# A change to a kernel

A Trainium2 kernel in raw Bass. Each change is traced through the code before it is run; then its result is given, and at the end why.

## The inputs

From the reference program:

~~~python
kernel_name = 'mk_gps_d2_gnn_r16_f355c3'
~~~

The reference program's inputs, by name, type and shape:

~~~text
x: float32 [625, 768]
src: int32 [10000]
dst: int32 [10000]
edge_type_3: int32 [10000]
node_type_3: int32 [625]
L0_gnn_node_emb: float32 [3, 128]
L0_gnn_w_rel1: float32 [3, 896, 896]
L0_gnn_w_root1: float32 [896, 896]
L0_gnn_b1: float32 [896]
L0_gnn_w_rel2: float32 [3, 896, 768]
L0_gnn_w_root2: float32 [896, 768]
L0_gnn_b2: float32 [768]
L0_gnn_w_rel3: float32 [3, 768, 768]
L0_gnn_w_root3: float32 [768, 768]
L0_gnn_b3: float32 [768]
L0_mix_W_qkv: float32 [768, 2304]
L0_mix_b_qkv: float32 [2304]
L0_mix_W_proj: float32 [768, 768]
L0_mix_b_proj: float32 [768]
L0_mix_random_features: float32 [256, 64]
L0_ffn_w_fc: float32 [192, 768]
L0_ffn_b_fc: float32 [192]
L0_ffn_w_proj: float32 [768, 192]
L0_ffn_b_proj: float32 [768]
L0_ffn_alpha_e: float32 [3]
L0_ffn_alpha_r: float32 [3]
L1_gnn_W: float32 [768, 768]
L1_gnn_b: float32 [768]
L1_mix_W_qkv: float32 [768, 2304]
L1_mix_W_proj: float32 [768, 768]
L1_mix_b_proj: float32 [768]
L1_mix_gamma: float32 [768]
L1_mix_beta: float32 [768]
L1_mix_random_features: float32 [256, 64]
L1_ffn_Wg_s: float32 [1, 768, 1536]
L1_ffn_Wu_s: float32 [1, 768, 1536]
L1_ffn_Wd_s: float32 [1, 1536, 768]
L1_ffn_Wg_r: float32 [8, 768, 1536]
L1_ffn_Wu_r: float32 [8, 768, 1536]
L1_ffn_Wd_r: float32 [8, 1536, 768]
L1_ffn_W_router: float32 [768, 8]
L1_ffn_expert_bias: float32 [8]
~~~

## The kernel

This version passes the check below. Parts that the changes do not touch are left out, as marked.

~~~python
from contextlib import ExitStack
import numpy as np
import concourse.bass as bass
from concourse import mybir
F32 = mybir.dt.float32
F32R = mybir.dt.float32r
BF16 = mybir.dt.bfloat16
F16 = mybir.dt.float16
I32 = mybir.dt.int32
U32 = mybir.dt.uint32
ALU = mybir.AluOpType
ACT = mybir.ActivationFunctionType
AX = mybir.AxisListType
P = 128
NODES = 625
TT = (NODES + P - 1) // P
TS = [min(P, NODES - P * t) for t in range(TT)]
ROWS = [(t, 0, P) for t in range(TT - 1)] + [(TT - 1, 0, 112), (TT - 1, 112, TS[TT - 1])]
HN = 314
NT = 2 * HN
# ... lines 21 to 28 left out
RELS = 3
HEADS = 12
PAIRS = HEADS // 2
DH = 64
VW = 2 * DH + 2
MF = 256
# ... lines 35 to 40 left out
RING_SLOTS = 2
def weight_view(w):
    return w.rearrange("(k p) n -> p k n", p=P)
class Ring:
    def __init__(self, k):
        self.one = k.one[:]
        self.raw = k.sb("ring_raw", [P, RING_SLOTS, WE_GNN], F32)
        self.hi = k.sb("ring_hi", [P, RING_SLOTS, WE_GNN], F32R)
# ... lines 49 to 55 left out
class Stream:
# ... lines 57 to 63 left out
    def views(self, n):
        kt, cols, _ = self.chunks[n]
        slot = (self.base + n) % RING_SLOTS
        return [b[:, slot, 0:kt * cols].rearrange("p (k c) -> p k c", c=cols) for b in (self.ring.hi, self.ring.lo)]
# ... lines 68 to 73 left out
    for c0, c1, src in parts:
        sp.dma_start(dst[:, :, c0:c1], src).then_inc(ring.loaded[g % RING_SLOTS], 16)
def split_chunk(pool, st, n):
    g, ring = st.base + n, st.ring
    size = st.chunks[n][0] * st.chunks[n][1]
    raw, hi, lo = [b[:, g % RING_SLOTS, 0:size] for b in (ring.raw, ring.hi, ring.lo)]
    pool.wait_ge(ring.loaded[g % RING_SLOTS], ring.landed(g))
    pool.tensor_tensor(hi, raw, ring.one.broadcast_to([P, size]), ALU.mult).then_inc(ring.hi_done, 1)
    pool.wait_ge(ring.hi_done, g + 1)
    pool.tensor_tensor(lo, raw, hi.bitcast(F32), ALU.subtract).then_inc(ring.lo_done, 1)
# ... lines 84 to 104 left out
def attend_chunks(w_qkv):
    pw = weight_view(w_qkv)
    chunks = {}
    for c, n in enumerate(V_CHUNK):
        chunks[n] = (KD, 256, [(0, 256, pw[:, :, 2 * D + c * 256:2 * D + (c + 1) * 256])])
    for p, n in enumerate(PAIR_CHUNK):
# ... lines 111 to 120 left out
def split_product(pe, out, lhs, rhs, first, last):
    for i, (a, b) in enumerate(((0, 0), (0, 1), (1, 0))):
        mm = pe.matmul(out, lhs[a], rhs[b], start=(first and i == 0), stop=(last and i == 2))
    return mm
def split_product_wide(pe, bank_pair, lhs, rhs, first, last):
    for i, (a, b) in enumerate(((0, 0), (0, 1), (1, 0))):
        for h in range(2):
            mm = pe.matmul(bank_pair[:, h, 0:HN], lhs[a], rhs(b, h),
                           start=(first and i == 0), stop=(last and i == 2))
    return mm
def halves(t):
    return t.rearrange("p (h n) -> p h n", h=2)
# ... lines 133 to 146 left out
        bank = k.banks[2 * (t % 2) + j // 4]
        mm = pe.transpose(bank[:, (j % 4) * P:(j % 4) * P + ts], src[0:ts, j * P:(j + 1) * P], k.ident[0:ts, 0:ts])
    return mm
def to_feature_major_act(act, k, dst, t, turned, hi_done):
    act.wait_ge(turned, t + 1)
    for b, (j0, j1) in enumerate(((0, 4), (4, KD))):
        src = k.banks[2 * (t % 2) + b][:, 0:(j1 - j0) * P].rearrange("p (j n) -> p j n", n=P)[:, :, 0:TS[t]]
        act.activation(dst[:, j0:j1, 0, t * P:t * P + TS[t]], src, ACT.Copy).then_inc(hi_done, 1)
def to_feature_major_dve(dve, k, dst, t, hi_done, lo_done):
    dve.wait_ge(hi_done, 2 * t + 2)
    for b, (j0, j1) in enumerate(((0, 4), (4, KD))):
        src = k.banks[2 * (t % 2) + b][:, 0:(j1 - j0) * P].rearrange("p (j n) -> p j n", n=P)[:, :, 0:TS[t]]
        ins = dve.tensor_tensor(dst[:, j0:j1, 1, t * P:t * P + TS[t]], src,
                                dst[:, j0:j1, 0, t * P:t * P + TS[t]].bitcast(F32), ALU.subtract)
# ... lines 161 to 168 left out
def phase_norm(k, name, keep=False):
    with ExitStack() as ctx:
# ... lines 171 to 180 left out
        def _(dve):
# ... lines 182 to 184 left out
            for t in range(TT):
# ... lines 186 to 188 left out
                dve.tensor_scalar(xn[0:ts, t % slots, :], k.x[0:ts, t, :], k.mv[0:ts, t, 0:1], k.rstd[0:ts, t:t + 1],
                                  ALU.subtract, ALU.mult).then_inc(s["xn_ready"], 1)
# ... lines 191 to 212 left out
    dve.wait_ge(s["root_ready"], 1)
    link(dve.reciprocal(k.rstd[:], k.root[:]))
    link(dve.tensor_tensor(k.tmp5[:], k.rstd[:], k.rstd[:], ALU.mult))
    link(dve.tensor_tensor(k.tmp5[:], k.tmp5[:], k.ve[:], ALU.mult))
    link(dve.tensor_scalar(k.tmp5[:], k.tmp5[:], -0.5, 1.5, ALU.mult, ALU.add))
    link(dve.tensor_tensor(k.rstd[:], k.rstd[:], k.tmp5[:], ALU.mult))
def phase_attend(k, name, second, b_qkv, rf):
    FUNC = ACT.Exp if second else ACT.Relu
    KV_SCALE = 1.0 / MF if second else 1.0 / (DH * MF)
    with ExitStack() as ctx:
        k.begin(ctx)
        st = k.streams[name]
        vt = k.sb(f"{name}_v", [P, TT, HEADS, VW], F32R)
        early = k.a[:].rearrange("p t d -> p (t d)")
        vf = early[:, 0:512].rearrange("p (a n) -> p a n", a=2)
        rff = early[:, 512:1024]
        rfin = early[:, 1024:1024 + 2 * DH].rearrange("p (a d) -> p a d", a=2)
        qk = k.sb(f"{name}_qk", [P, 2, 2, NT], F32R)
        phik = k.sb(f"{name}_phik", [P, TT, 2, 512], F32R)
        phiq = k.sb(f"{name}_phiq", [P, 4, 2, NT], F32R)
        at_f = feature_major(k.a)
        kv = k.sb(f"{name}_kv", [P, 2, 4, P], F32R)
        kvf = k.sb(f"{name}_kvf", [P, 4, P], F32)
        kvt = k.sb(f"{name}_kvt", [P, 4, DH], F32)
        rfbd = k.sb(f"{name}_rfbd", [P, 2, 512], F32R)
        if second:
            scratch = k.x[:].rearrange("p t d -> p (t d)")
            pf = scratch[:, 0:2 * NT].rearrange("p (a n) -> p a n", a=2)
            sqf = scratch[:, 2 * NT:4 * NT].rearrange("p (a n) -> p a n", a=2)
            den = scratch[:, 4 * NT:5 * NT]
            sq = k.sb(f"{name}_sq", [P, 2, 2, NT], F32R)
            nh = k.sb(f"{name}_nh", [P, 512], F32R)
            tiny = k.sb(f"{name}_tiny", [P, 1], F32)
            k.x_dram = k.nc.dram_tensor("x_dram", (NODES, D), F32).ap()
        else:
            bv = k.sb(f"{name}_bv", [P, D], F32)
            bq = k.sb(f"{name}_bq", [P, 2 * PAIRS], F32)
        s = signals(k, name, (
            "saved", "rf_in", "bias_in", "chain", "ones_set", "rf_turned", "rf_bd", "rf_hi", "rf_ready", "v_mm", "v_f", "v_hi",
            "v_lo", "qk_mm", "qk_hi", "qk_lo", "sq_hi", "sq_lo", "pk_mm", "pk_f", "pk_hi", "pk_lo",
            "pq_mm", "pq_f", "pq_hi", "pq_lo", "kv_mm", "kv_part", "kv_f", "kv_hi", "kv_lo", "at_mm", "den_f", "num_f",
            "at_out"))
        st.freed.update({n: (s["v_mm"], TT * (c + 1)) for c, n in enumerate(V_CHUNK)})
        st.freed.update({n: (s["qk_mm"], 2 * (p + 1)) for p, n in enumerate(PAIR_CHUNK)})
        block = ctx.enter_context(k.nc.Block())
        KEYS, QUERIES = 1, 0
# ... lines 259 to 268 stand in the diff
            return slice(hd * DH, (hd + 1) * DH)
        def other(hd):
            return slice((1 - hd) * DH, (2 - hd) * DH)
        def num_pair(hd):
            return k.pair[0] if hd == 0 else k.pair[3]
        @block.sync
        def _(sp):
            if second:
                for t, r0, r1 in ROWS:
                    sp.dma_start(k.x_dram[t * P + r0:t * P + r1, :], k.x[r0:r1, t, :]).then_inc(s["saved"], 16)
            stream_loads(sp, st)
        @block.gpsimd
        def _(pool):
            k.clear_last(pool)
            def next_split(n):
                pool.wait_ge(*st.freed[n - RING_SLOTS])
                if n < len(st.chunks):
                    split_chunk(pool, st, n)
                else:
                    split_chunk(pool, st.next, n - len(st.chunks))
            def square_low(p):
                for a in (KEYS, QUERIES):
                    pool.wait_ge(s["sq_hi"], qk_count(p, a))
                    if p >= 1:
                        if a == KEYS:
                            pool.wait_ge(s["pk_mm"], TT * p)
                        else:
                            pool.wait_ge(s["pq_mm"], 4 * p)
                    pool.tensor_tensor(sq[:, a, 1, :], sqf[:, a, :], sq[:, a, 0, :].bitcast(F32), ALU.subtract)\
                        .then_inc(s["sq_lo"], 1)
            split_chunk(pool, st, 1)
            next_split(2)
            next_split(3)
            if second:
                square_low(0)
            next_split(4)
            next_split(5)
            for p in range(1, PAIRS):
                if second:
                    square_low(p)
                if p + 5 <= len(st.chunks):
                    next_split(p + 5)
        @block.tensor
        def _(pe):
            def values(c):
                pe.wait_ge(*st.split(V_CHUNK[c]))
                wh = st.views(V_CHUNK[c])
                for t in range(TT):
                    i = c * TT + t
                    if i >= 2:
                        pe.wait_ge(s["v_lo"] if second else s["v_f"], i - 1)
                    for j in range(KD):
                        mm = split_product(pe, k.banks[i % 2][0:TS[t], 0:256],
                                           [k.xt[:, j, a, t * P:t * P + TS[t]] for a in range(2)],
                                           [w[:, j, :] for w in wh], j == 0, j == KD - 1)
                    mm.then_inc(s["v_mm"], 1)
            def project_unit(p, u):
                if p == PAIRS:
                    return
                a, j = (KEYS, QUERIES)[u // KD], u % KD
                n = PAIR_CHUNK[p]
                if u == 0:
                    pe.wait_ge(*st.split(n))
                    if p >= 2:
                        pe.wait_ge(s["kv_f"], p - 1)
                mm = split_product_wide(pe, qk_pair[a], [w[:, j, a * P:(a + 1) * P] for w in st.views(n)],
                                        lambda b, h: k.xt[:, j, b, h * HN:(h + 1) * HN], j == 0, j == KD - 1)
                if j == KD - 1:
                    mm.then_inc(s["qk_mm"], 1)
            def features_k(p):
                pe.wait_ge(s["qk_lo"], qk_count(p, KEYS))
                for t in range(TT):
                    i = p * TT + t
                    if i >= 2:
                        pe.wait_ge(s["pk_hi"] if second else s["pk_lo"], i - 1)
# ... lines 344 to 389 stand in the diff
                    pe.wait_ge(s["sq_hi"] if second else s["qk_lo"], qk_count(p + 1, KEYS))
                elif p >= 1:
                    pe.wait_ge(s["kv_f"], p)
                for m in range(4):
                    hd, e = divmod(m, 2)
                    for t in range(TT):
                        for a in range(2):
                            mm = pe.matmul(kv_bank(hd)[:, e, :], phik[0:TS[t], t, a, m * P:(m + 1) * P],
                                           vt[0:TS[t], t, 2 * p + hd, :], start=(t == 0 and a == 0),
                                           stop=(t == TT - 1 and a == 1))
                mm.then_inc(s["kv_mm"], 1)
            def attend(p):
                pe.wait_ge(s["kv_lo"], p + 1)
                pe.wait_ge(s["pq_lo"], 4 * (p + 1))
                groups = [(num_pair(hd), (2 * hd, 2 * hd + 1)) for hd in (1, 0)] if second else [(k.pair[0], range(4))]
                for pair, features in groups:
                    for m in features:
                        mm = split_product_wide(pe, pair, [kv[:, a, m, :] for a in range(2)],
                                                lambda b, h: phiq[:, m, b, h * HN:(h + 1) * HN],
                                                m == features[0], m == features[-1])
                    mm.then_inc(s["at_mm"], 1)
            values(0)
            values(1)
            pe.wait_ge(s["rf_in"], 16)
            for a in range(2):
                mm = pe.transpose(k.banks[7][0:DH, a * P:(a + 1) * P], rfin[:, a, :], k.ident[:])
            mm.then_inc(s["rf_turned"], 1)
            for u in range(2 * KD):
                project_unit(0, u)
            values(2)
            pe.wait_ge(s["rf_ready"], 1)
            for p in range(PAIRS):
                features_k(p)
                features_q(p)
                keys_values(p)
                for u in range(TT + 4, 2 * KD):
                    project_unit(p + 1, u)
                attend(p)
        @block.scalar
        def _(act):
            act.dma_start(rfin, rf.rearrange("(a p) d -> p a d", p=P)).then_inc(s["rf_in"], 16)
            if not second:
                act.dma_start(bv[:], b_qkv[2 * D:3 * D].partition_broadcast(P)).then_inc(s["bias_in"], 16)
                act.dma_start(bq[:], b_qkv[0:2 * D].rearrange("(j p) -> p j", p=P),
                              allow_slow_non_contiguous=True).then_inc(s["bias_in"], 16)
# ... lines 435 to 442 left out
                    src = vf[0:TS[t], i % 2, :]
                act.activation(dst, src.rearrange("p (h d) -> p h d", d=DH), ACT.Copy).then_inc(s["v_hi"], 1)
            def qk_high(p, a):
                act.wait_ge(s["qk_mm"], qk_count(p, a))
                if p >= 1:
                    if a == KEYS:
                        act.wait_ge(s["pk_mm"], TT * p)
                    else:
                        act.wait_ge(s["pq_mm"], 4 * p)
                src, dst = qk_pair[a][:, :, 0:HN], halves(qk[:, a, 0, :])
                if second:
                    act.activation(dst, src, ACT.Copy).then_inc(s["qk_hi"], 1)
                else:
                    if p == 0 and a == KEYS:
                        act.wait_ge(s["bias_in"], 32)
                    act.activation(dst, src, ACT.Identity, bias=bq[:, a * PAIRS + p:a * PAIRS + p + 1])\
                        .then_inc(s["qk_hi"], 1)
            def squares(p, a):
                src = qk_pair[a][:, :, 0:HN]
                if p == 0:
                    act.wait_ge(s["saved"], 16 * len(ROWS))
                else:
                    act.wait_ge(s["sq_lo"], qk_count(p - 1, a))
                act.wait_ge(s["qk_lo"], qk_count(p, a))
                act.activation(halves(sqf[:, a, :]), src, ACT.Square)
                act.activation(halves(sq[:, a, 0, :]), src, ACT.Square).then_inc(s["sq_hi"], 1)
            for i in range(2 * TT):
                v_high(i)
            act.wait_ge(s["rf_bd"], 1)
            act.activation(rfbd[:, 0, :], rff, ACT.Copy).then_inc(s["rf_hi"], 1)
            qk_high(0, KEYS)
            qk_high(0, QUERIES)
            if second:
                squares(0, KEYS)
                squares(0, QUERIES)
            for i in range(2 * TT, 3 * TT):
                v_high(i)
            for p in range(PAIRS):
                for t in range(TT):
                    i = p * TT + t
                    act.wait_ge(s["pk_mm"], i + 1)
                    if p >= 1 and t == 0:
                        act.wait_ge(s["kv_mm"], p)
                    if second:
                        if t >= 2:
# ... lines 488 to 511 stand in the diff
                    act.wait_ge(s["kv_f"], p)
                for hd in range(2):
                    ins = act.activation(kvt[:, 2 * hd:2 * hd + 2, :], kv_bank(hd)[:, :, DH + 2:VW], ACT.Copy, scale=KV_SCALE)
                ins.then_inc(s["kv_part"], 1)
                act.wait_ge(s["kv_f"], p + 1)
                act.activation(kv[:, 0, :, :], kvf[:], ACT.Copy).then_inc(s["kv_hi"], 1)
                if p + 1 < PAIRS:
                    qk_high(p + 1, QUERIES)
                if second:
                    if p >= 1:
                        act.wait_ge(s["at_out"], p)
                    for n, hd in enumerate((1, 0)):
                        act.wait_ge(s["at_mm"], 2 * p + n + 1)
                        act.activation(halves(den[own(hd), :]), num_pair(hd)[other(hd), :, 0:HN], ACT.Identity,
                                       bias=tiny[other(hd), 0:1]).then_inc(s["den_f"], 1)
                    if p + 1 < PAIRS:
                        squares(p + 1, QUERIES)
                else:
                    act.wait_ge(s["at_mm"], p + 1)
                    act.activation(halves(at_f[:, p, :]), k.pair[0][:, :, 0:HN], ACT.Copy).then_inc(s["at_out"], 1)
        @block.vector
        def _(dve):
            link = Link(dve, s["chain"])
            dve.memset(vt[:, :, :, DH:DH + 2].bitcast(F32), 0.0)
            dve.memset(kvf[:], 0.0)
            if second:
                dve.memset(tiny[:], 1e-6)
                dve.memset(nh[:].bitcast(F32), 0.0)
            link(dve.memset(rff, 0.0))
            ins = dve.memset(vt[:, :, :, DH:DH + 1].bitcast(F32), 1.0)
            if second:
                for hd in range(2):
                    ins = dve.memset(nh[own(hd), hd * MF:(hd + 1) * MF].bitcast(F32), -0.5)
            link(ins)
            if not second:
                dve.wait_ge(s["bias_in"], 32)
            def v_low(i):
                c, t = divmod(i, TT)
                dst = vt[0:TS[t], t, 4 * c:4 * c + 4, DH + 2:VW]
                hi = vt[0:TS[t], t, 4 * c:4 * c + 4, 0:DH].bitcast(F32)
                src = k.banks[i % 2][0:TS[t], 0:256] if second else vf[0:TS[t], i % 2, :]
                dve.wait_ge(s["v_hi"], i + 1)
                dve.tensor_tensor(dst, src.rearrange("p (h d) -> p h d", d=DH), hi, ALU.subtract).then_inc(s["v_lo"], 1)
            def values(c):
                for i in range(c * TT, (c + 1) * TT):
                    t = i - c * TT
                    if not second:
                        dve.wait_ge(s["v_mm"], i + 1)
                        if i >= 2:
                            dve.wait_ge(s["v_lo"], i - 1)
                        dve.tensor_tensor(vf[0:TS[t], i % 2, :], k.banks[i % 2][0:TS[t], 0:256],
                                          bv[0:TS[t], c * 256:(c + 1) * 256], ALU.add).then_inc(s["v_f"], 1)
                        if t >= 1:
                            v_low(i - 1)
                    else:
                        v_low(i)
                if not second:
                    v_low((c + 1) * TT - 1)
            def qk_low(p, a):
                dve.wait_ge(s["qk_hi"], qk_count(p, a))
                src, hi = qk_pair[a][:, :, 0:HN], halves(qk[:, a, 0, :].bitcast(F32))
                if second:
                    ins = dve.tensor_tensor(halves(qk[:, a, 1, :]), src, hi, ALU.subtract)
                else:
                    ins = dve.scalar_tensor_tensor(halves(qk[:, a, 1, :]), src, bq[:, a * PAIRS + p:a * PAIRS + p + 1], hi,
                                                   ALU.add, ALU.subtract)
                ins.then_inc(s["qk_lo"], 1)
            values(0)
            values(1)
            dve.wait_ge(s["rf_turned"], 1)
            for hd in range(2):
                ins = dve.tensor_copy(rff[own(hd), hd * MF:(hd + 1) * MF], k.banks[7][0:DH, 0:MF])
                if hd == 0:
                    link(ins)
            ins.then_inc(s["rf_bd"], 1)
            dve.wait_ge(s["rf_hi"], 1)
            dve.tensor_tensor(rfbd[:, 1, :], rff, rfbd[:, 0, :].bitcast(F32), ALU.subtract).then_inc(s["rf_ready"], 1)
            qk_low(0, KEYS)
            qk_low(0, QUERIES)
            values(2)
            for p in range(PAIRS):
                for t in range(TT):
                    dve.wait_ge(s["pk_hi"], p * TT + t + 1)
                    hi = phik[0:TS[t], t, 0, :].bitcast(F32)
# ... lines 596 to 613 stand in the diff
                    dve.wait_ge(s["kv_lo"], p)
                    dve.wait_ge(s["kv_hi"], p)
                for hd in range(2):
                    ms = slice(2 * hd, 2 * hd + 2)
                    ins = dve.scalar_tensor_tensor(kvf[:, ms, own(hd)], kv_bank(hd)[:, :, 0:DH], KV_SCALE, kvt[:, ms, :],
                                                   ALU.mult, ALU.add)
                    if second:
                        ins = dve.tensor_scalar(kvf[:, ms, other(hd)], kv_bank(hd)[:, :, DH:DH + 1].broadcast_to([P, 2, DH]),
                                                KV_SCALE, None, ALU.mult)
                ins.then_inc(s["kv_f"], 1)
                dve.wait_ge(s["kv_hi"], p + 1)
                dve.tensor_tensor(kv[:, 1, :, :], kvf[:], kv[:, 0, :, :].bitcast(F32), ALU.subtract).then_inc(s["kv_lo"], 1)
                if p + 1 < PAIRS:
                    qk_low(p + 1, QUERIES)
                if second:
                    for n, hd in enumerate((1, 0)):
                        dve.wait_ge(s["at_mm"], 2 * p + n + 1)
                        dve.tensor_copy(halves(at_f[own(hd), p, :]), num_pair(hd)[own(hd), :, 0:HN]).then_inc(s["num_f"], 1)
                    dve.wait_ge(s["den_f"], 2 * p + 2)
                    link(dve.reciprocal(den, den))
                    dve.wait_ge(s["num_f"], 2 * p + 2)
                    dve.tensor_tensor(at_f[:, p, :], at_f[:, p, :], den, ALU.mult).then_inc(s["at_out"], 1)
CHECK_AT = 12
INVERSE_AT = (0, 1, 2, 3, 6, 7)
def phase_project(k, name, second, b_proj, x_src, gamma=None, beta=None):
    with ExitStack() as ctx:
        k.begin(ctx)
        st = k.streams[name]
        at = k.sb(f"{name}_at", [P, KD, 2, NT], F32R) if second else \
            k.gnn[:, RELS * TT * NT:(RELS * TT + 2 * KD) * NT].rearrange("p (j a n) -> p j a n", j=KD, a=2)
        bp = k.sb(f"{name}_bp", [P, D], F32)
        at_f = feature_major(k.a)
        if second:
            gb = k.sb(f"{name}_gb", [P, 2, D], F32)
            y_sb = k.sb(f"{name}_y", [P, TT, D], F32)
        else:
            raw = k.sb("count_raw", [P, TT, NT], F32)
            quot = k.sb("digit_quot", [P, 2, NT], F32)
            upper = k.sb("digit_upper", [P, 2, NT], F32)
            quot2 = k.sb("digit_quot2", [P, 2, NT], F32)
            shift = k.sb("digit_shift", [P, 1], F32)
            over = k.sb("count_over", [P, 2], F32R)
            checks = k.sb("count_checks", [P, TT + 5], F32)
        s = signals(k, name, (
            "small", "x_loaded", "chain", "t_hi", "t_lo", "proj_mm", "proj_out", "var_ready", "root_ready", "raw_loaded", "ones_f", "ones_r",
            "shift_made", "quot", "upper", "quot2", "low", "top_digit", "decoded", "over_made", "check_mm"))
# ... lines 660 to 673 left out
        def _(pe):
            for c in range(3):
                pe.wait_ge(*st.split(c))
                wh = st.views(c)
                for t in range(TT):
# ... lines 679 to 681 left out
                    for j in range(KD):
                        if i == 0:
                            pe.wait_ge(s["t_lo"], j + 1)
                        mm = split_product(pe, k.banks[4 + i % 2][0:TS[t], 0:256],
# ... lines 686 to 688 left out
                    if not second and i == CHECK_AT:
                        pe.wait_ge(s["ones_r"], 1)
                        pe.wait_ge(s["decoded"], TT)
                        for r in range(RELS):
                            for u in range(TT):
                                for h in range(2):
                                    pe.matmul(k.pair[0][:, h, 0:HN], k.ones[:], k.C[:, r, u, h * HN:(h + 1) * HN],
# ... lines 696 to 728 left out
        def _(dve):
# ... lines 730 to 758 left out
            def steps_to_take():
# ... lines 760 to 762 left out
                link(dve.tensor_reduce(b, k.pair[0][:, :, 0:HN], AX.XY, ALU.add))
# ... lines 764 to 774 left out
            for j in range(KD):
                dve.wait_ge(s["t_hi"], j + 1)
                dve.tensor_tensor(at[:, j, 1, :], at_f[:, j, :], at[:, j, 0, :].bitcast(F32), ALU.subtract)\
# ... lines 778 to 781 left out
            if second:
                for t in range(TT):
                    ins = dve.tensor_scalar(y_sb[0:TS[t], t, :], k.x[0:TS[t], t, :], k.mv[0:TS[t], t, 0:1],
                                            k.rstd[0:TS[t], t:t + 1], ALU.subtract, ALU.mult)
# ... lines 786 to 801 left out
            if second:
# ... lines 803 to 805 left out
                for op in range(4):
                    for t in range(TT):
                        ts = TS[t]
                        y = y_sb[0:ts, t, :]
                        if op == 0:
                            ins = dve.tensor_scalar(y, y, k.mv[0:ts, t, 0:1], k.rstd[0:ts, t:t + 1], ALU.subtract, ALU.mult)
                        elif op == 3:
# ... lines 813 to 837 left out
def phase_start(k, src, dst, edge_type):
    flat = k.psum[:].rearrange("p b n -> p (b n)")
    with ExitStack() as ctx:
# ... lines 841 to 858 left out
        def _(sp):
            for i, e in enumerate((src, dst, edge_type)):
# ... lines 861 to 878 left out
        def _(dve):
# ... lines 880 to 887 left out
            def low(i):
                t, j0, j1 = X_TURNS[i]
                dve.wait_ge(s["hi_done"], i + 1)
                at = slice(t * P, t * P + TS[t])
                dve.tensor_tensor(k.xt[:, j0:j1, 1, at], x_turned(j0, j1, TS[t]), k.xt[:, j0:j1, 0, at].bitcast(F32),
                                  ALU.subtract).then_inc(s["lo_done"], 1)
# ... lines 894 to 911 left out
            for t in range(TT):
                ts = TS[t]
                dve.tensor_scalar(xn[0:ts, t, :], k.x[0:ts, t, :], k.mv[0:ts, t, 0:1], k.rstd[0:ts, t:t + 1],
                                  ALU.subtract, ALU.mult).then_inc(s["xn_ready"], 1)
# ... lines 916 to 923 left out
        def _(act):
            act.wait_ge(s["var_ready"], 1)
            act.activation(k.root[:], k.ve[:], ACT.Sqrt).then_inc(s["root_ready"], 1)
            for i, (t, j0, j1) in enumerate(X_TURNS):
# ... lines 928 to 957 left out
def phase_recount(k, src, dst, edge_type, node_emb, node_type):
    flat = k.psum[:].rearrange("p b n -> p (b n)")
    with ExitStack() as ctx:
# ... lines 961 to 973 left out
        own = k.sb("own_type", [RELS, 1], F32)
# ... lines 975 to 983 left out
        def _(sp):
            for i, e in enumerate((src, dst, edge_type)):
# ... lines 986 to 990 left out
        def _(pool):
            k.clear_last(pool)
            pool.iota(iota_i[:], [[1, SW]], base=0, channel_multiplier=0).then_inc(s["iota_made"], 1)
            pool.iota(own[:], [[0, 1]], base=0, channel_multiplier=1,
                      allow_small_or_imprecise_dtypes=True).then_inc(s["own_made"], 1)
        @block.vector
        def _(dve):
# ... lines 998 to 1033 left out
            dve.tensor_scalar(onehot[:, 0:NODES], type_f[:], own[:, 0:1], None, ALU.is_equal).then_inc(s["emb_made"], 1)
            dve.wait_ge(s["emb_hi"], 1)
            dve.tensor_tensor(halves(k.et[:, 0, 1, :]), k.pair[3][:, :, 0:HN], halves(k.et[:, 0, 0, :].bitcast(F32)),
                              ALU.subtract)
        @block.scalar
        def _(act):
            act.wait_ge(s["emb_ready"], 1)
            act.activation(halves(k.et[:, 0, 0, :]), k.pair[3][:, :, 0:HN], ACT.Copy).then_inc(s["emb_hi"], 1)
        @block.tensor
        def _(pe):
# ... lines 1044 to 1055 left out
            for h in range(2):
                mm = pe.matmul(k.pair[3][:, h, 0:HN], emb_sb[:], onehot[:, h * HN:(h + 1) * HN], start=True, stop=True)
            mm.then_inc(s["emb_ready"], 1)
def phase_rgcn(k, name, h_in, h_out, d_in, d_out, bias, layer):
    kt, mt = d_in // P, d_out // P
    cuts = column_cuts(d_out)
    with ExitStack() as ctx:
# ... lines 1063 to 1072 left out
        if layer == 0:
            pos = k.sb(f"{name}_pos", [P, HN], F32)
            cnt = k.sb(f"{name}_cnt", [P, HN], F32)
# ... lines 1076 to 1108 left out
        def _(pe):
            def sum_counts(r):
                if r == 2:
                    pe.wait_ge(s["sum_read"], 2)
                for t in range(TT):
                    for h in range(2):
                        mm = pe.matmul(k.pair[2 + r % 2][:, h, 0:HN], k.ones[:], k.C[:, r, t, h * HN:(h + 1) * HN],
# ... lines 1116 to 1120 left out
            for kind, c, r in jobs:
                w = cuts[c][1]
                if kind == "Y":
                    pe.wait_ge(*st.split(4 * c + r))
                    wh = st.views(4 * c + r)
                    for t in range(TT):
# ... lines 1127 to 1129 left out
                        for j in range(kt):
                            mm = split_product(pe, k.banks[i % 3][0:TS[t], 0:w],
# ... lines 1132 to 1137 left out
                for m in range(w // P):
                    i = g_at[c, r] + m
                    pair = k.pair[2 + i % 2]
                    if i >= 2:
                        pe.wait_ge(s["g_read"], i - 1)
                    elif layer == 0:
                        pe.wait_ge(s["sum_read"], 2 * RELS)
                    if kind == "G":
                        v = y_at[c, r]
                        pe.wait_ge(s["y_lo"], TT * (v + 1))
                        for t in range(TT):
                            for a in range(2):
                                for h in range(2):
                                    mm = pe.matmul(pair[:, h, 0:HN], y[0:TS[t], v % 2, t, a, m * P:(m + 1) * P],
                                                   k.C[0:TS[t], r, t, h * HN:(h + 1) * HN],
                                                   start=(t == 0 and a == 0), stop=(t == TT - 1 and a == 1))
                    else:
                        pe.wait_ge(*st.split(4 * c + 3))
                        wh = st.views(4 * c + 3)
                        for j in range(kt):
                            mm = split_product_wide(pe, pair, [v[:, j, m * P:(m + 1) * P] for v in wh],
                                                    lambda b_, h: h_in(j)[:, b_, h * HN:(h + 1) * HN], j == 0, j == kt - 1)
                    mm.then_inc(s["g_mm"], 1)
        @block.scalar
        def _(act):
            for kind, c, r in jobs:
# ... lines 1164 to 1173 left out
                elif kind == "G" and r == 2:
# ... lines 1175 to 1179 left out
        def _(dve):
            link = Link(dve, s["chain"])
            def inverse(r, h):
                dve.wait_ge(s["sum_mm"], r + 1)
                sums = k.pair[2 + r % 2][:, h, 0:HN]
# ... lines 1185 to 1189 left out
                link(dve.tensor_tensor(k.inv[:, r, h * HN:(h + 1) * HN], cnt[:], pos[:], ALU.mult))
            dve.wait_ge(s["small"], 16)
            for kind, c, r in jobs:
                w = cuts[c][1]
                if kind == "Y":
                    v = y_at[c, r]
                    for t in range(TT):
                        i = TT * v + t
                        dve.wait_ge(s["y_hi"], i + 1)
                        dve.tensor_tensor(y[0:TS[t], v % 2, t, 1, 0:w], k.banks[i % 3][0:TS[t], 0:w],
                                          y[0:TS[t], v % 2, t, 0, 0:w].bitcast(F32), ALU.subtract).then_inc(s["y_lo"], 1)
# ... lines 1201 to 1203 left out
                for m in range(w // P):
                    i = g_at[c, r] + m
                    src = k.pair[2 + i % 2][:, :, 0:HN]
                    sum_ = acc[:, m, :]
                    dve.wait_ge(s["g_mm"], i + 1)
                    if kind == "G" and r == 0:
                        if c > 0:
                            dve.wait_ge(s["h_lo"], 2 * (c - 1) + m + 1)
                        dve.tensor_tensor(halves(sum_), src, halves(k.inv[:, r, :]), ALU.mult).then_inc(s["g_read"], 1)
                        dve.wait_ge(s["g_read"], i + 1)
                    elif kind == "G":
                        dve.tensor_tensor(halves(part), src, halves(k.inv[:, r, :]), ALU.mult).then_inc(s["g_read"], 1)
                        dve.wait_ge(s["g_read"], i + 1)
                        link(dve.tensor_tensor(sum_, sum_, part, ALU.add))
                    else:
                        dve.scalar_tensor_tensor(halves(sum_), src, b[:, 2 * c + m:2 * c + m + 1], halves(sum_),
                                                 ALU.add, ALU.add).then_inc(s["g_read"], 1)
                        dve.wait_ge(s["g_read"], i + 1)
                    if kind == "G" and r == 2:
                        dve.tensor_scalar(sum_, sum_, 0.0, None, ALU.max).then_inc(s["h_f"], 1)
                        if m == w // P - 1:
                            for m2 in range(w // P):
                                o = 2 * c + m2
                                dve.wait_ge(s["h_hi"], o + 1)
                                dve.tensor_tensor(h_out(o)[:, 1, :], acc[:, m2, :], h_out(o)[:, 0, :].bitcast(F32),
                                                  ALU.subtract).then_inc(s["h_lo"], 1)
# ... lines 1230 to 1282 left out
        second = lambda j: hb[:, j, :, :]
# ... lines 1284 to 1291 left out
def phase_ffn(k, name, w_fc, b_fc, w_proj, b_proj, alpha_e, alpha_r):
    with ExitStack() as ctx:
# ... lines 1294 to 1327 left out
        def _(dve):
# ... lines 1329 to 1335 left out
            for i, (c0, c1) in enumerate(spans):
# ... lines 1337 to 1348 left out
            for g in range(2):
                w = w1f[:, g, :]
                link(dve.tensor_copy(w.rearrange("p (b n) -> p b n", b=2), pr_t[g]))
                for i, (c0, c1) in enumerate(spans):
# ... lines 1353 to 1355 left out
            dve.tensor_tensor(w0[:, 1, :, :], w0f[:], w0[:, 0, :, :].bitcast(F32), ALU.subtract).then_inc(s["w_lo"], 1)
            dve.tensor_tensor(w1[:, 1, :, :], w1f[:], w1[:, 0, :, :].bitcast(F32), ALU.subtract).then_inc(s["w_lo"], 1)
            for g in range(2):
                dve.wait_ge(s["h_mm"], g + 1)
                link(dve.tensor_scalar(halves(hf[:, g, :]), k.pair[g][0:HP, :, 0:HN], bf[:, g:g + 1], None, ALU.add))
# ... lines 1361 to 1367 left out
            for g in range(2):
                dve.wait_ge(s["h_hi"], g + 1)
                dve.tensor_tensor(h[:, g, 1, :], hf[:, g, :], h[:, g, 0, :].bitcast(F32), ALU.subtract).then_inc(s["h_lo"], 1)
# ... lines 1371 to 1387 left out
        def _(pe):
# ... lines 1389 to 1399 left out
            for g in range(2):
                for j in range(KD):
                    mm = split_product_wide(pe, k.pair[g][0:HP], [w0[:, a, j, g * HP:(g + 1) * HP] for a in range(2)],
                                            lambda b, hh: k.xt[:, j, b, hh * HN:(hh + 1) * HN], j == 0, j == KD - 1)
                mm.then_inc(s["h_mm"], 1)
            pe.wait_ge(s["h_lo"], 2)
            for i in range(2 * TT):
# ... lines 1407 to 1409 left out
                for g in range(2):
                    mm = split_product(pe, k.banks[4 + i % 2][0:TS[t], 0:384],
# ... lines 1412 to 1414 left out
def phase_gcn(k, name, bias):
    with ExitStack() as ctx:
# ... lines 1417 to 1439 left out
        def _(dve):
# ... lines 1441 to 1457 left out
            def y_low(i):
                c, t = divmod(i, TT)
                dve.wait_ge(s["y_hi"], i + 1)
                dve.tensor_tensor(y[0:TS[t], t, 1, c * 256:(c + 1) * 256], yf[0:TS[t], i % 2, :],
                                  y[0:TS[t], t, 0, c * 256:(c + 1) * 256].bitcast(F32), ALU.subtract).then_inc(s["y_lo"], 1)
# ... lines 1463 to 1489 left out
        def _(pe):
# ... lines 1491 to 1496 left out
            for c in range(3):
                pe.wait_ge(*st.split(c))
                wh = st.views(c)
                for t in range(TT):
# ... lines 1501 to 1503 left out
                    for j in range(KD):
                        mm = split_product(pe, k.banks[i % 2][0:TS[t], 0:256],
# ... lines 1506 to 1526 left out
def phase_router(k, name, w_router, bias, shared_src):
    with ExitStack() as ctx:
# ... lines 1529 to 1554 left out
        before = k.sb(f"{name}_before", [P, EXPERTS + 1], F32)
# ... lines 1556 to 1597 left out
        def _(pe):
            pe.wait_ge(s["w_lo"], 1)
            for t in range(TT):
                for j in range(KD):
                    mm = split_product(pe, k.banks[0][0:TS[t], t * EXPERTS:(t + 1) * EXPERTS],
# ... lines 1603 to 1622 left out
        def _(dve):
# ... lines 1624 to 1633 left out
            dve.tensor_tensor(w[:, 1, :, :], wf[:], w[:, 0, :, :].bitcast(F32), ALU.subtract).then_inc(s["w_lo"], 1)
# ... lines 1635 to 1647 left out
            dve.tensor_tensor(gap[:], top[:, :, 1], top[:, :, 0], ALU.subtract).then_inc(s["gap_made"], 1)
# ... lines 1649 to 1658 left out
            dve.tensor_tensor(wt_hl[:, 1, :, :], wt[:], wt_hl[:, 0, :, :].bitcast(F32), ALU.subtract)
# ... lines 1660 to 1678 left out
            link(dve.tensor_tensor(expert_f[:], expert_f[:], begun[:, :, EXPERTS], ALU.subtract))
# ... lines 1680 to 1722 left out
def phase_shared_expert(k, name, wg, wu, wd, routed):
    SPL = 4
    CH = 6
    with ExitStack() as ctx:
# ... lines 1727 to 1756 left out
        def _(pool):
            k.clear_last(pool)
            def unit(half, n, first):
                for i in range(CH):
# ... lines 1761 to 1767 left out
                    pool.tensor_tensor(wlo[:, spl, :], raw[:, slot, :], whi[:, spl, :].bitcast(F32),
                                       ALU.subtract).then_inc(s["lo_done"], 1)
            run(pool, unit)
        def banks_of(half, f):
            q = (f + half) % 2
            return k.pair[2 * q], k.pair[2 * q + 1]
# ... lines 1774 to 1776 left out
        def _(pe):
# ... lines 1778 to 1780 left out
            def unit(half, n, first):
                for c in range(2):
                    for f in range(3 * c, 3 * c + 3):
# ... lines 1784 to 1787 left out
                        elif not first and f == 0:
                            pe.wait_ge(s["hf"], n * FT)
                        elif not first:
                            pe.wait_ge(s["o_read"], n * (2 * TT))
                        for g, pair in ((0, pg), (1, pu)):
# ... lines 1793 to 1795 left out
                            for j in range(KD):
                                mm = split_product_wide(pe, pair, [w[:, j, m * P:(m + 1) * P] for w in wh],
                                                        lambda b, h: k.xt[:, j, b, h * HN:(h + 1) * HN],
# ... lines 1799 to 1803 left out
                for c in range(2):
                    pe.wait_ge(s["lo_done"], n * CH + (5 + c))
                    wh = views(half, 4 + c)
                    for t in range(TT):
# ... lines 1808 to 1812 left out
                        for f in range(FT):
                            if i == 0:
                                pe.wait_ge(s["h_lo"], n * FT + (f + 1))
                            mm = split_product(pe, out_bank(half, i)[0:TS[t], 0:GC],
# ... lines 1817 to 1842 left out
        def _(act):
            def unit(half, n, first):
                for f in range(FT):
# ... lines 1846 to 1848 left out
                    act.activation(halves(act_g[:, f % 2, :]), banks_of(half, f)[0][:, :, 0:HN], ACT.Silu).then_inc(s["silu"], 1)
# ... lines 1850 to 1855 left out
        def _(dve):
            def unit(half, n, first):
                def low(f):
                    dve.wait_ge(s["h_hi"], n * FT + (f + 1))
                    dve.tensor_tensor(ht[:, f, 1, :], hf[:, f % 2, :], ht[:, f, 0, :].bitcast(F32),
                                      ALU.subtract).then_inc(s["h_lo"], 1)
                for f in range(FT):
# ... lines 1863 to 1866 left out
                    dve.tensor_tensor(halves(hf[:, f % 2, :]), banks_of(half, f)[1][:, :, 0:HN],
                                      halves(act_g[:, f % 2, :]), ALU.mult).then_inc(s["hf"], 1)
# ... lines 1869 to 1901 left out
        src = (g, u)[part // 2][:, 3 * (part % 2):3 * (part % 2) + 3, c * CH_COLS:(c + 1) * CH_COLS]
# ... lines 1903 to 1905 left out
        src = d[:, c * DT:(c + 1) * DT, half * DC:(half + 1) * DC]
        dst = dst.rearrange("p (k c) -> p k c", c=DC)
    sp.dma_start(dst, src).then_inc(k.moe_loaded[LOADED_BY[slot]], 16)
def phase_routed_experts(k, name, routed, out):
    with ExitStack() as ctx:
# ... lines 1911 to 1984 left out
        def weight_low(eng, done, j, i):
            slot = i % RING
            eng.wait_ge(s["hi_done"], j * NC + (i + 1))
            eng.tensor_tensor(wlo[:, slot, :], raw[:, slot, :], whi[:, slot, :].bitcast(F32), ALU.subtract).then_inc(done, 1)
# ... lines 1989 to 2071 left out
        def _(dve):
# ... lines 2073 to 2079 left out
            def hidden_low(j, c):
                dve.wait_ge(s["ht_hi"], HCH * j + (c + 1))
                dve.tensor_tensor(ht[:, c * DT:(c + 1) * DT, 1, :], h_bank(c).rearrange("p (f n) -> p f n", n=BLK),
                                  ht[:, c * DT:(c + 1) * DT, 0, :].bitcast(F32), ALU.subtract).then_inc(s["ht_lo"], 1)
            def gathered_low(j, part):
                j0, j1, bank = X_PARTS[part]
                dve.wait_ge(s["x_hi"], 2 * j + (part + 1))
                dve.tensor_tensor(xg[:, j0:j1, 1, :], bank[:, 0:(j1 - j0) * BLK].rearrange("p (q n) -> p q n", n=BLK),
                                  xg[:, j0:j1, 0, :].bitcast(F32), ALU.subtract).then_inc(s["x_lo"], 1)
# ... lines 2089 to 2112 left out
        def _(pe):
# ... lines 2114 to 2125 left out
            def chunk(j, i):
# ... lines 2127 to 2147 left out
                for q in range(tiles):
                    mm = split_product(pe, out, [left[q][:, a, :] for a in range(2)], [b[:, q, :] for b in w],
# ... lines 2150 to 2212 left out
def build(nc, I, out):
    with ExitStack() as ctx:
        k = Kit(nc, ctx)
        k.x_in = I["x"]
        psum = ctx.enter_context(nc.psum_tensor("psum", [P, 8, 512], F32))
        k.psum = psum
        k.banks = [psum[:, b, :] for b in range(8)]
        k.pair = [psum[:, 2 * b:2 * b + 2, :] for b in range(4)]
# ... lines 2221 to 2245 left out
        for st, after in zip(in_order, in_order[1:]):
# ... lines 2247 to 2278 left out
~~~

## The check

Each version is built for the chip and then run in the instruction-level simulator with its race detector on. The run must end, and the outputs must be finite and agree with the reference within bounds. A version can fail by a data race, a semaphore race, a deadlock, NaN or inf, wrong values, a read of memory that it has not written, or a refusal by the build. The simulator fills memory that was never written with NaN and refuses most reads of bytes that still belong to an earlier tile.

## Change 1, to the kernel above

~~~diff
--- before.py
+++ after.py
@@ -259,10 +259,13 @@
         qk_pair = {KEYS: k.pair[1], QUERIES: k.pair[2]}
         def qk_count(p, a):
             return 2 * p + (1 if a == KEYS else 2)
-        def key_bank(t):
-            return k.banks[6 + t % 2][0:TS[t], 0:512]
+        def key_pair(t):
+            return k.pair[3] if t % 2 == 0 else k.pair[0]
+        def key_banks(t):
+            return key_pair(t)[0:TS[t], :, 0:MF]
         def query_pair(m):
-            return k.pair[0] if m % 2 == 0 else k.pair[3]
+            return k.pair[0] if m < 2 else k.pair[3]
+        Q_ORDER = (0, 2, 1, 3)
         def kv_bank(hd):
             return k.pair[1][:, hd, 0:2 * VW].rearrange("p (e v) -> p e v", v=VW)
         def own(hd):
@@ -344,46 +347,53 @@
                     if t < 2 and p >= 1:
                         pe.wait_ge(s["pq_hi"] if second else s["pq_lo"], 4 * p)
                         if second:
-                            pe.wait_ge(s["den_f"], 2 * p - 1)
-                            pe.wait_ge(s["num_f"], 2 * p - 1)
-                    out = key_bank(t)
-                    mm = split_product(pe, out, [qk[:, KEYS, a, t * P:t * P + TS[t]] for a in range(2)],
-                                       [rfbd[:, a, :] for a in range(2)], True, not second)
+                            pe.wait_ge(s["den_f"], 2 * p - 1 + t)
+                            pe.wait_ge(s["num_f"], 2 * p - 1 + t)
+                        elif t == 1:
+                            pe.wait_ge(s["at_out"], p)
+                    if p == 0 and t == 1:
+                        pe.wait_ge(s["v_lo"], 3 * TT)
+                    tokens = slice(t * P, t * P + TS[t])
+                    for n, (a, b) in enumerate(((0, 0), (0, 1), (1, 0))):
+                        for hd in range(2):
+                            mm = pe.matmul(key_pair(t)[0:TS[t], hd, 0:MF], qk[own(hd), KEYS, a, tokens],
+                                           rfbd[own(hd), b, hd * MF:(hd + 1) * MF], start=(n == 0),
+                                           stop=(n == 2 and not second))
                     if second:
                         if t == 0:
                             pe.wait_ge(s["sq_lo"], qk_count(p, KEYS))
                         for a in range(2):
-                            mm = pe.matmul(out, sq[:, KEYS, a, t * P:t * P + TS[t]], nh[:], start=False, stop=(a == 1))
+                            for hd in range(2):
+                                mm = pe.matmul(key_pair(t)[0:TS[t], hd, 0:MF], sq[own(hd), KEYS, a, tokens],
+                                               nh[own(hd), hd * MF:(hd + 1) * MF], start=False, stop=(a == 1))
                     mm.then_inc(s["pk_mm"], 1)
                     project_unit(p + 1, t)
             def features_q(p):
-                for m in range(4):
-                    i = p * 4 + m
-                    if m == 0:
+                for g in range(2):
+                    if g == 0:
                         pe.wait_ge(s["qk_lo"], qk_count(p, QUERIES))
-                        if p == 0:
-                            pe.wait_ge(s["v_lo"], 3 * TT)
-                        elif second:
-                            pe.wait_ge(s["den_f"], 2 * p)
-                            pe.wait_ge(s["num_f"], 2 * p)
-                        else:
-                            pe.wait_ge(s["at_out"], p)
-                    if m == 1:
                         pe.wait_ge(s["pk_hi"] if second else s["pk_lo"], TT * (p + 1))
-                    if m >= 2:
-                        pe.wait_ge(s["pq_hi"] if second else s["pq_lo"], i - 1)
-                    pair = query_pair(m)
-                    mm = split_product_wide(pe, pair, [rfbd[:, a, m * P:(m + 1) * P] for a in range(2)],
-                                            lambda b, h: qk[:, QUERIES, b, h * HN:(h + 1) * HN], True, not second)
+                    else:
+                        pe.wait_ge(s["pq_hi"] if second else s["pq_lo"], 4 * p + 2)
+                    for n, (a, b) in enumerate(((0, 0), (0, 1), (1, 0))):
+                        for h in range(2):
+                            for m in (g, 2 + g):
+                                rows = own(m // 2)
+                                mm = pe.matmul(query_pair(m)[:, h, 0:HN], rfbd[rows, a, m * P:(m + 1) * P],
+                                               qk[rows, QUERIES, b, h * HN:(h + 1) * HN], start=(n == 0),
+                                               stop=(n == 2 and not second))
                     if second:
-                        if m == 0:
+                        if g == 0:
                             pe.wait_ge(s["sq_lo"], qk_count(p, QUERIES))
                         for a in range(2):
                             for h in range(2):
-                                mm = pe.matmul(pair[:, h, 0:HN], nh[:, m * P:(m + 1) * P],
-                                               sq[:, QUERIES, a, h * HN:(h + 1) * HN], start=False, stop=(a == 1))
-                    mm.then_inc(s["pq_mm"], 1)
-                    project_unit(p + 1, TT + m)
+                                for m in (g, 2 + g):
+                                    rows = own(m // 2)
+                                    mm = pe.matmul(query_pair(m)[:, h, 0:HN], nh[rows, m * P:(m + 1) * P],
+                                                   sq[rows, QUERIES, a, h * HN:(h + 1) * HN], start=False, stop=(a == 1))
+                    mm.then_inc(s["pq_mm"], 2)
+                    project_unit(p + 1, TT + 2 * g)
+                    project_unit(p + 1, TT + 2 * g + 1)
             def keys_values(p):
                 pe.wait_ge(s["pk_lo"], TT * (p + 1))
                 if p + 1 < PAIRS:
@@ -488,24 +498,24 @@
                             act.wait_ge(s["pk_lo"], i - 1)
                         elif p >= 1:
                             act.wait_ge(s["pq_lo"], 4 * p)
-                        act.activation(pf[0:TS[t], t % 2, 0:512], key_bank(t), FUNC).then_inc(s["pk_f"], 1)
-                    act.activation(phik[0:TS[t], t, 0, :], key_bank(t), FUNC).then_inc(s["pk_hi"], 1)
-                for m in range(4):
-                    i = p * 4 + m
+                        act.activation(pf[0:TS[t], t % 2, 0:512].rearrange("p (e n) -> p e n", n=MF), key_banks(t), FUNC).then_inc(s["pk_f"], 1)
+                    act.activation(phik[0:TS[t], t, 0, :].rearrange("p (e n) -> p e n", n=MF), key_banks(t), FUNC).then_inc(s["pk_hi"], 1)
+                for n, m in enumerate(Q_ORDER):
+                    i = p * 4 + n
                     src = query_pair(m)[:, :, 0:HN]
                     act.wait_ge(s["pq_mm"], i + 1)
-                    if p >= 1 and m == 0:
+                    if p >= 1 and n == 0:
                         act.wait_ge(s["at_mm"], 2 * p if second else p)
                     if second:
-                        if m >= 2:
+                        if n >= 2:
                             act.wait_ge(s["pq_lo"], i - 1)
                         else:
                             act.wait_ge(s["pk_lo"], TT * (p + 1))
-                        act.activation(halves(pf[:, m % 2, :]), src, FUNC).then_inc(s["pq_f"], 1)
+                        act.activation(halves(pf[:, n % 2, :]), src, FUNC).then_inc(s["pq_f"], 1)
                     act.activation(halves(phiq[:, m, 0, :]), src, FUNC).then_inc(s["pq_hi"], 1)
-                    if m == 0 and p + 1 < PAIRS:
+                    if n == 1 and p + 1 < PAIRS:
                         qk_high(p + 1, KEYS)
-                    if m == 1 and p + 1 < PAIRS and second:
+                    if n == 2 and p + 1 < PAIRS and second:
                         squares(p + 1, KEYS)
                 act.wait_ge(s["kv_mm"], p + 1)
                 if p >= 1:
@@ -596,18 +606,19 @@
                     if second:
                         ins = dve.tensor_tensor(phik[0:TS[t], t, 1, :], pf[0:TS[t], t % 2, 0:512], hi, ALU.subtract)
                     else:
-                        ins = dve.scalar_tensor_tensor(phik[0:TS[t], t, 1, :], key_bank(t), 0.0, hi, ALU.max, ALU.subtract)
+                        ins = dve.scalar_tensor_tensor(phik[0:TS[t], t, 1, :].rearrange("p (e n) -> p e n", n=MF), key_banks(t), 0.0,
+                                                       hi.rearrange("p (e n) -> p e n", n=MF), ALU.max, ALU.subtract)
                     ins.then_inc(s["pk_lo"], 1)
-                for m in range(4):
-                    dve.wait_ge(s["pq_hi"], p * 4 + m + 1)
+                for n, m in enumerate(Q_ORDER):
+                    dve.wait_ge(s["pq_hi"], p * 4 + n + 1)
                     hi = phiq[:, m, 0, :].bitcast(F32)
                     if second:
-                        ins = dve.tensor_tensor(phiq[:, m, 1, :], pf[:, m % 2, :], hi, ALU.subtract)
+                        ins = dve.tensor_tensor(phiq[:, m, 1, :], pf[:, n % 2, :], hi, ALU.subtract)
                     else:
                         ins = dve.scalar_tensor_tensor(halves(phiq[:, m, 1, :]), query_pair(m)[:, :, 0:HN], 0.0, halves(hi),
                                                        ALU.max, ALU.subtract)
                     ins.then_inc(s["pq_lo"], 1)
-                    if m == 0 and p + 1 < PAIRS:
+                    if n == 1 and p + 1 < PAIRS:
                         qk_low(p + 1, KEYS)
                 dve.wait_ge(s["kv_part"], p + 1)
                 if p >= 1:
~~~

### Trace

1. Hunks in order.
- Helpers: `key_bank(t)` (banks 6/7, 512 columns) becomes `key_pair(t)`, pair 3 (banks 6,7) for even t and pair 0 (banks 0,1) for odd t, 256 columns per bank. `query_pair` is pair 0 for m=0,1 and pair 3 for m=2,3. `Q_ORDER` is new.
- PE `features_k`: `den_f`/`num_f` thresholds per t, `at_out` and `v_lo` waits moved in, K=64 matmuls on `own(hd)` rows of `qk`, `rfbd`, `sq`, `nh`.
- PE `features_q`: groups g=0,1 of m=(g, 2+g), K=64, `pq_mm` raised by 2, two project units per group.
- Act: 3-D views for keys, query order, `pf[n % 2]`, `qk_high` at n==1, `squares` at n==2.
- DVE: the same views and order, `qk_low` at n==1.

2. Is dropping half of the contraction exact? `rff` is zeroed, then filled only at `rff[own(hd), hd * MF:(hd + 1) * MF]`, and `rfbd` is its hi/lo. `nh` is 0 except -0.5 in the same blocks. Key columns hd*256.. therefore need only rows `own(hd)`. Query m covers columns 128m..128m+127: m=0,1 lie in block 0 and m=2,3 in block 1, so `own(m // 2)` is right. The product set (0,0),(0,1),(1,0) is unchanged: keys take `qk[a]` and `rfbd[b]`, queries take `rfbd[a]` and `qk[b]`.

3. Are two row tiles ever in one bank? The Trainium skill's PSUM page says TensorE writes from different row tiles into one bank and quadrant collide. Keys: hd=0 (rows 0-63) writes bank 6 or 0, hd=1 (rows 64-127) bank 7 or 1. Queries: m=g goes to banks 0/1, m=2+g to banks 6/7. Concurrent tiles have separate banks. Across uses, t=4 leaves rows-64 data in bank 7 and t=3 in bank 1; g=0 then writes bank 1 from rows 0, but only after `pk_hi`/`pk_lo >= TT * (p + 1)`, which needs those products complete. Project units use banks 2-5.

4. Do start flags clear a neighbour? Each bank holds one group at a time: (t,hd) for keys, (m,h) for queries. `start=(n == 0)` occurs once per bank, since hd or (h,m) are inner loops hitting distinct banks. The square terms have `start=False` and end with `stop=(a == 1)`. No open group shares a bank.

5. Bank reuse in `features_k`, p=0. t=0 writes pair 3; bank 7 held the rf transpose, whose reader DVE precedes `rf_ready`, awaited before the loop. t=1 writes pair 0, used by `values` through `banks[i % 2]`. The moved `v_lo >= 15` closes that: on the first pass `v_lo(i)` follows `v_f` and on the second it follows Act's `v_hi` and reads the bank itself. t=2 awaits count 1 (t=0 read), t=3 count 2, t=4 count 3: same-parity pairs are released.

6. p=1. t=0 into pair 3: the wait for `pq_hi`/`pq_lo` of 4 frees queries m=2,3. On the second pass `attend(0)` put hd=1 in pair 3 first; `den_f`,`num_f >= 1` are exactly those reads. t=1 into pair 0 wants 2 of each, the hd=0 reads. On the first pass attend uses pair 0 only, and t=1 awaits `at_out >= 1`. For p=5 the values are 9 then 10, and `at_out` 5: the same pattern. TT is odd, but the parity is by t, and t=4 of the previous p is followed by the queries, so nothing slips.

7. `features_q`. g=0 overwrites both pairs: keys are released by `TT * (p + 1)`, and attend's readers were already awaited at t=0 and t=1. g=1 awaits `4 * p + 2`, meaning n=0 (m=0) and n=1 (m=2), precisely both earlier occupants. On the second pass `pq_hi` is enough, since DVE reads `pf`; on the first, `pq_lo` covers DVE's PSUM read.

8. `mm.then_inc(s["pq_mm"], 2)`: do counts fit? After g=0 it is 4p+2, after g=1 4p+4. Act waits 4p+1, 4p+2 for m=0,2 and 4p+3, 4p+4 for m=1,3, matching `Q_ORDER`. The last matmul is m=2+g; m=g's is earlier, and matmuls complete in program order by the TensorE page. Pool's and `qk_high`'s `4 * p` are met only at the end of g=1. Is an increment of 2 legal? The skill's overview lists 1 for compute semaphores; no printed line elsewhere uses 2 on an engine instruction. Some refusal risk stays, though the API takes an amount.

9. Projection. Units 0-4 come from keys, 5,6 after g=0, 7,8 after g=1, 9-11 later: each once. Unit 0 writes pair 1, behind `qk_lo` and, when second, the t=0 `sq_lo` wait, which still precedes it. Unit 6 writes pair 2 after g=0, which has awaited `qk_lo` and `sq_lo` for QUERIES. `keys_values` takes pair 1 after `sq_hi`/`qk_lo` of p+1.

10. Could Act, DVE and PE form a cycle? Act n=1 needs 4p+2, then `qk_high(p+1, KEYS)` needs `qk_mm` 2p+3, from unit 5, issued right after g=0 with no wait between. PE g=1 needs `pq_hi` 4p+2, posted before that `qk_high`, or `pq_lo` 4p+2, which DVE posts before `qk_low`. DVE then awaits `qk_hi` from Act's n=1. Act n=2 needs g=1 and `pq_lo` 4p+1; `squares` then needs `qk_lo` 2p+3, which DVE gives after n=1. PE `keys_values` awaits that `sq_hi`. All advance. At p=0, `v_lo` 15 comes from DVE's `values(2)`, which needs only `v_hi` and work PE has already issued. Pool's `square_low(0)` waits on squares which Act runs before the last `v_high`; the chunk order constants are left out, but unit 0 keeps its place ahead of the new t=1 wait.

11. SBUF hazards. `pf[n % 2]`: n=2 awaits `pq_lo` 4p+1, n=3 awaits 4p+2, n=0,1 the key lows; DVE reads `pf[:, n % 2]`, in agreement. `phiq` rewrites start at n==0 after `at_mm`. `qk` KEYS hi is rewritten after `pk_mm >= TT * (p+1)`. `sq` hi for QUERIES is rewritten after `qk_high` saw `pq_mm` 4(p+1).

12. Act against DVE in one bank: on the first pass Act moves to the other pair for t+1 or n=1, and returns only after a PE write which awaited the low. `squares` awaits `qk_lo`. No overlap.

13. Shapes: `key_banks(t)` is [ts,2,256]; `phik`, `pf` and `hi` rearranged with n=256 match. Outputs are [128,256] or [128,314] fp32, inside one 2 KiB bank; operands start at partition 0 or 64 on both sides, legal row tiles. Both `own` and `MF` are in scope.

14. Weighing: no fault met. The riskiest access is the odd-t key write into pair 0, closed by `v_lo >= 3 * TT` at p=0 and by `at_out` or `den_f`/`num_f` at 2p later. The remaining doubt is the increment of 2 and the K=64 float32r tiles at the builder. The forecast is a pass.

Verdict before the run: it passes the check (chance of passing: 86 in 100).

### Result

The version passed the check. It also gave the right result on a Trainium2 chip.

## Why change 1 passed

A near version failed with a data race:

~~~text
PsumBankConflict: PSUM bank conflict (core 0): PE WRITE(psum) and the earlier DVE READ(psum) both use PSUM bank 1, partitions 0-31, and nothing orders them: the earlier instruction is DVE instruction #244 and engine PE is only synchronized with DVE instructions through #242.
Prior Instruction I-3368 : DVE TensorTensor wait:S[m0_v_lo]>=12 out=[dt.float32@a_sb_set+256:[[3840, 128], [1, 256]]] in=[dt.float32@psum_set+512:[[4096, 128], [1, 256]], dt.float32@m0_bv_set+512:[[768, 128], [1, 256]]] op=AluOpType.add  update:S[m0_v_f]++1
[cut]
~~~

From that version to this one:

~~~diff
--- before.py
+++ after.py
@@ -352,4 +352,6 @@
                         elif t == 1:
                             pe.wait_ge(s["at_out"], p)
+                    if p == 0 and t == 1:
+                        pe.wait_ge(s["v_lo"], 3 * TT)
                     tokens = slice(t * P, t * P + TS[t])
                     for n, (a, b) in enumerate(((0, 0), (0, 1), (1, 0))):
@@ -371,6 +373,4 @@
                     if g == 0:
                         pe.wait_ge(s["qk_lo"], qk_count(p, QUERIES))
-                        if p == 0:
-                            pe.wait_ge(s["v_lo"], 3 * TT)
                         pe.wait_ge(s["pk_hi"] if second else s["pk_lo"], TT * (p + 1))
                     else:
~~~

The change moves the odd-t key products into pair 0, banks 0 and 1, where `values` puts its chunks through `k.banks[i % 2]`. At p=0 the first such write is t=1 in `features_k`. The lines that keep it right are `if p == 0 and t == 1:` with `pe.wait_ge(s["v_lo"], 3 * TT)`: 15 lows mean that every value bank has been read, because on the first pass `v_f` precedes `v_low` on DVE, and on the second `v_low` reads the bank itself.

The near version kept that wait in `features_q`, after all the key products. Its message shows the result: a PE write to bank 1 against a DVE read at `psum_set+512`, an add with the bias that waits for `v_lo` >= 12 and raises `v_f`. That is the `vf` add at i=13 (`i - 1` is 12, 13 % 2 is bank 1, bias columns from 512 are c=2). PE was synchronized with DVE only through #242, and the read is #244. The PE write is the t=1 key product: it has no wait on these reads in the near version, while t=2 already waits for `pk_hi` or `pk_lo`, and on the first pass the `pk_lo` it needs is raised only after DVE has finished `values(2)`. The rule comes from the message, and the PSUM page agrees: two engines on one bank and quadrant must be ordered.

For p>=1, `at_out` or the `den_f` and `num_f` counts at 2p order the same write.

The trace in hindsight. The forecast was right. Step 5 decided it, and step 14 named the same access and wait as the riskiest; the near version's race bears this out. Steps 6 to 8 recount correctly: 1 then 2 at p=1, 9 then 10 at p=5, and `pq_mm` 4p+2 then 4p+4.

In step 11, "`phiq` rewrites start at n==0 after `at_mm`" and "`qk` KEYS hi is rewritten after `pk_mm >= TT * (p+1)`" both match the code. 

Step 8's doubt about an increment of 2 and step 14's about K=64 float32r tiles are settled: the build took both, and the chip run gave the right result. Step 10 rested partly on chunk constants that are left out.

To carry over. When a PSUM output moves to other banks, find the last readers of those banks from the phase before, and check that the wait covering them stands before the first write there, not before a later one.
